# A change to a kernel

A Trainium2 kernel in raw Bass. Each change is traced through the code before it is run; then its result is given, and at the end why.

## The inputs

From the reference program:

~~~python
kernel_name = 'mk_seq_preln_d1_jaxref_r8_ea6a46'
_drawn_inputs = setup_inputs
def setup_inputs(seed: int=0):
    np.random.seed(seed)
    _w = jnp.asarray
    def _L0_attn_setup():
        import jax, jax.numpy as jnp
        import numpy as np
        NQ, NKV, HD, SW = (32, 8, 64, 64)
        QM = NQ // NKV
        def _rope_tables(L):
            inv_freq = (1.0 / 1024.0) ** jnp.linspace(0.0, 1.0, HD // 4)
            inv_freq = jnp.concatenate([inv_freq, jnp.zeros(HD // 4)])
            theta = jnp.arange(L, dtype=jnp.float32)[:, None] * inv_freq[None, :]
            return (jnp.cos(theta), jnp.sin(theta))
        def _apply_rope(x, cos, sin):
            x1, x2 = jnp.split(x, 2, axis=-1)
            return jnp.concatenate([x1 * cos + x2 * sin, -x1 * sin + x2 * cos], axis=-1)
        key = jax.random.key(seed)
        k1, k2, k3 = jax.random.split(key, 3)
        B, L, D = (1, 256, 256)
        x = jax.random.normal(k1, (B, L, D), jnp.float32)
        W_qkv = jax.random.normal(k2, (D, (NQ + 2 * NKV) * HD), jnp.float32) * 0.02
        W_out = jax.random.normal(k3, (NQ * HD, D), jnp.float32) * 0.02
        s = jnp.zeros((1, NKV, QM), jnp.float32)
        return {'x': x, 'W_qkv': W_qkv, 'W_out': W_out, 's': s}
    _L0_attn_in = _L0_attn_setup()
    def _L0_ffn_setup():
        import math
        import jax, jax.numpy as jnp
        import numpy as np
        NUM_EXPERTS = 8
        TOP_K = 2
        CAP_FACTOR = 1.25
        D_MODEL = 256
        D_HIDDEN = 1024
        B, S = (4, 256)
        key = jax.random.key(seed)
        ks = jax.random.split(key, 6)
        x = jax.random.normal(ks[0], (B, S, D_MODEL), dtype=jnp.float32)
        gating_w = jax.random.normal(ks[1], (D_MODEL, NUM_EXPERTS), dtype=jnp.float32) * (1.0 / math.sqrt(D_MODEL))
        w1 = jax.random.normal(ks[2], (NUM_EXPERTS, D_MODEL, D_HIDDEN), dtype=jnp.float32) * (1.0 / math.sqrt(D_MODEL))
        b1 = jnp.zeros((NUM_EXPERTS, D_HIDDEN), dtype=jnp.float32)
        w2 = jax.random.normal(ks[3], (NUM_EXPERTS, D_HIDDEN, D_MODEL), dtype=jnp.float32) * (1.0 / math.sqrt(D_HIDDEN))
        b2 = jnp.zeros((NUM_EXPERTS, D_MODEL), dtype=jnp.float32)
        return {'x': x, 'gating_w': gating_w, 'w1': w1, 'b1': b1, 'w2': w2, 'b2': b2}
    _L0_ffn_in = _L0_ffn_setup()
    _d = {'L0_attn_x': _L0_attn_in['x'], 'L0_attn_W_qkv': _L0_attn_in['W_qkv'], 'L0_attn_W_out': _L0_attn_in['W_out'], 'L0_attn_s': _L0_attn_in['s'], 'L0_ffn_gating_w': _L0_ffn_in['gating_w'], 'L0_ffn_w1': _L0_ffn_in['w1'], 'L0_ffn_b1': _L0_ffn_in['b1'], 'L0_ffn_w2': _L0_ffn_in['w2'], 'L0_ffn_b2': _L0_ffn_in['b2']}
    _x0 = _d['L0_attn_x']
    _d['L0_attn_x'] = jax.random.normal(jax.random.fold_in(jax.random.key(seed), 1), (4, 512, 256), dtype=_x0.dtype)
    del _x0
    return _d
def setup_inputs(seed=0):
    import zlib
    import numpy as np
    out = dict(_drawn_inputs(seed))
    spreads = {'L0_attn_s': (0.0, 0.1), 'L0_ffn_b1': (0.0, 0.1), 'L0_ffn_b2': (0.0, 0.1)}
    factors = {}
    for name, (base, spread) in spreads.items():
        noise = np.random.default_rng([zlib.crc32(name.encode()), seed]).standard_normal(out[name].shape)
        drawn = base * np.exp(spread * noise) if base else spread * noise
        out[name] = jnp.asarray(drawn.astype(out[name].dtype))
    for name, factor in factors.items():
        out[name] = (out[name] * factor).astype(out[name].dtype)
    return out
~~~

## The kernel

This version passes the check below. Parts that the changes do not touch are left out, as marked.

~~~python
from contextlib import ExitStack
import concourse.bass as bass
from concourse import mybir
from concourse.alu_op_type import AluOpType as ALU
F32 = mybir.dt.float32
F32R = mybir.dt.float32r
U32 = mybir.dt.uint32
ACT = mybir.ActivationFunctionType
AX = mybir.AxisListType.X
P = 128
B, L, D = 4, 512, 256
T = B * L
TILES = T // P
TPB = L // P
KC = D // P
NKV, QM, HD = 8, 4, 64
NQ = NKV * QM
GROUPS = B * NKV
BAND = 64
GW = QM * HD + 2 * HD
RH = HD // 4
PAIRS = QM // 2
UNITS = QM * TPB
E, HID, CAP, TOPK = 8, 1024, 640, 2
HC = HID // P
SLOTT = CAP // P
HALF = CAP // 2
EPS = 1e-5
SCALE = HD ** -0.5
MASKED = -3.0e38
NOWHERE = 1.0e6
ROW = D + 1 + E
RING = 8
BLK = 32
QUADS = P // BLK
BLOCKS = L // BLK
KV, Q01, Q23 = 0, 1, 2
CHUNKS = 3
def moe_layer(nc, x, w_qkv, w_out, sink, gate_w, w1, b1, w2, b2, rope, out):
    ctx = ExitStack()
    with ctx:
        slot_rows = nc.dram_tensor("slot_rows", (E * CAP, ROW), F32, kind="Internal").ap()
        v_rows = nc.dram_tensor("v_rows", (P, TPB * HD), F32, kind="Internal").ap()
        recip_rows = nc.dram_tensor("recip_rows", (P, BLK), F32, kind="Internal").ap()
        def sem(name):
            return ctx.enter_context(nc.semaphore(name))
        def sb(name, shape, dt=F32, c=ctx):
            return c.enter_context(nc.sbuf_tensor(name, shape, dt))
        banks = [ctx.enter_context(nc.psum_tensor(f"bank{i}", [P, 512], F32)) for i in range(8)]
        FFN2 = banks[3:8]
        PV, SCORE, PROJ = banks[0:4], banks[4:7], banks[7]
        SCORE_OF = [(1, 2), (0, 1), (2, 0), (1, 2), (0, 1), (2, 0), (1, 2), (1, 0)]
        LN_TILES = TILES - TPB
# ... lines 54 to 90 left out
        s_const = sem("s_const")
# ... lines 92 to 101 left out
        s_small_in = sem("s_small_in")
# ... lines 103 to 114 left out
        s_norm = sem("s_norm")
        s_norm_turned = sem("s_norm_turned")
        s_xT_hi = sem("s_xT_hi")
        s_xT_lo = sem("s_xT_lo")
        s_late = sem("s_late")
        s_turn = sem("s_turn")
        s_tile_in = [sem(f"s_tile_in{t}") for t in range(TPB)]
        s_proj = sem("s_proj")
        s_chunk_out = sem("s_chunk_out")
        s_swapped = [sem(f"s_swapped{i}") for i in range(CHUNKS)]
        s_rot = sem("s_rot")
        s_k_twice = sem("s_k_twice")
        s_v_turned = sem("s_v_turned")
# ... lines 128 to 164 left out
        s_scattered = sem("s_scattered")
# ... lines 166 to 193 left out
        MASK_W = 2 * L - P
        mask = sb("mask", [P, MASK_W], c=actx)
        rope_sb = sb("rope_sb", [P, 2, L], c=actx)
# ... lines 197 to 199 left out
        chunk_sb = [sb(f"chunk_sb{i}", [P, L], c=actx) for i in range(2)]
        swap_sb = [sb(f"swap_sb{i}", [P, L], c=actx) for i in range(2)]
        v_next = sb("v_next", [P, TPB, HD], c=actx)
        qk_st = [sb(f"qk_st{i}", [P, PAIRS + 1, L], c=actx) for i in range(2)]
# ... lines 204 to 206 left out
        probs_t = [sb(f"probs_t{i}", [P, BLOCKS, UNITS * BLK], c=actx) for i in range(2)]
# ... lines 208 to 212 left out
        recip = sb("recip", [P, BLK], c=actx)
        recip_t = sb("recip_t", [P, BLK], c=actx)
        recip_wide = sb("recip_wide", [P, QUADS, 2 * P], c=actx)
        heads_sb = sb("heads_sb", [P, QUADS, 2 * P], c=actx)
        ones, before = recip_wide[:, 0, 0:P], heads_sb[:, 0, 0:P]
        xn1 = y_sb[0][:, 0, :]
        actx.close()
        mctx = ExitStack()
        w1_raw = sb("w1_raw", [P, KC, HID], c=mctx)
        w2_raw = sb("w2_raw", [P, HC, D], c=mctx)
        b1_rows = sb("b1_rows", [E * HC, P], c=mctx)
        b1_sb = sb("b1_sb", [P, E, HC], c=mctx)
        b2_sb = sb("b2_sb", [P, E, D], c=mctx)
# ... lines 226 to 237 left out
        AHEAD = {
# ... lines 239 to 241 left out
        def start_ahead(eng, name):
            for s in AHEAD[name]:
                eng.sem_inc(s, 1)
        def later(n):
            return not isinstance(n, int) or n > 0
# ... lines 247 to 249 left out
        PROJ_AT = {-16: KV, -14: Q01, -6: Q23}
        CHUNK_OUT_AT = {-16: KV, -13: Q01, -5: Q23}
        TURN_V_AT, V_NEXT_AT = -8, -7
        ROT_AT = {-13: KV, -10: Q01, 2: Q23}
# ... lines 254 to 257 left out
        SINK_AT, DENOM_AT, RECIP_AT = 16, 17, 18
        HEADS_AT = {26: 0, 27: 1}
        Y_AT = {28: 0, 30: 1}
        RESIDUAL_AT = {29: 0, 31: 1}
        def head_tile(n):
            return 2 * (n // 8) + n % 2, n // 2 % TPB
# ... lines 264 to 278 left out
        STATS_AT = {16 + 1: 0, 16 + 3: 1, 16 + 5: 2, 16 + 7: 3}
        VAR_AT, STD_AT, RSTD_AT = 16 + 8, 16 + 9, 16 + 11
        TURN_X_AT = 32
        X2T_AT = {33: 0, 34: 1}
        NORM2_AT = {35: 0, 36: 1, 38: 2, 40: 3}
        IDS_AT, MEAN_PART_AT = 41, 42
        LOGITS_AT, CENTRE_AT, SCALE_AT = 48, 49, 50
        TOP_AT, SHIFT_AT, INDEX_AT, GATE_EXP_AT, ONEHOT_AT, CHOSEN_AT = 51, 52, 52, 53, 54, 55
        GATE_SUM_AT, GATES_AT, TOP_SUM_AT, WEIGHTS_AT = 56, 57, 58, 60
        COUNT_AT = 64
        PLACE_AT, PICK_AT, SLOT_AT, INDICES_AT = 65, 66, 68, 69
        SCATTER_AT = {75: 0, 76: 1, 78: 2, 91: 3, 92: 4, 94: 5, 107: 6, 108: 7}
        ROUTE_STEPS = 112
        def mean_part_of(eng):
            return eng.tensor_tensor(mean_part[:, :, :], mean_var[:, 0:TPB, 0].unsqueeze(2).broadcast_to([P, TPB, E]),
                                     gate_cols[:, :].unsqueeze(1).broadcast_to([P, TPB, E]), ALU.mult)
        def scale_logits(eng):
            return eng.tensor_tensor(logits[:, :, :], logits[:, :, :],
                                     rstd[:, 0:TPB].unsqueeze(2).broadcast_to([P, TPB, E]), ALU.mult)
        def shift_logits(eng):
            return eng.tensor_tensor(gates[:, :, :], logits[:, :, :],
                                     top_val[:, :, 0].unsqueeze(2).broadcast_to([P, TPB, E]), ALU.subtract)
        def mark_chosen(eng):
            return eng.tensor_tensor(chosen[:, :, :], onehot[:, :, 0, :].bitcast(F32),
                                     onehot[:, :, 1, :].bitcast(F32), ALU.add)
        def scale_gates(eng):
            return eng.tensor_tensor(gates[:, :, :], gates[:, :, :],
                                     gate_sum[:, :].unsqueeze(2).broadcast_to([P, TPB, E]), ALU.mult)
        def gates_of_chosen(eng):
            return eng.tensor_tensor(top_gates[:, :, :], gates[:, :, :], chosen[:, :, :], ALU.mult)
        def weights_of(eng):
            return eng.tensor_tensor(xn2[:, :, D + 1:ROW], gates[:, :, :],
                                     top_sum[:, :].unsqueeze(2).broadcast_to([P, TPB, E]), ALU.mult)
        def pick(eng):
            return eng.tensor_tensor(picked[:, :, :, :], onehot[:, :, :, :].bitcast(F32),
                                     prefix[:, :, :].unsqueeze(2).broadcast_to([P, TPB, TOPK, E]), ALU.mult)
        LATE_STATS_AT = {(b - 1) * UNITS + 3 + 2 * t: (b - 1) * TPB + t for b in range(1, B) for t in range(TPB)}
        LATE_VAR_AT, LATE_STD_AT, LATE_RSTD_AT = 2 * UNITS + 10, 2 * UNITS + 10, 2 * UNITS + 11
        LATE_PERIODS = [3, 4, 5, 6, 7, 8, 12, 13, 15, 16, 20, 21]
        LATE_NORM_AT = {p * UNITS + 6: i for i, p in enumerate(LATE_PERIODS)}
        LATE_TURN_AT = {p * UNITS + 12: i for i, p in enumerate(LATE_PERIODS)}
        LATE_HI_AT = {p * UNITS + 14: i for i, p in enumerate(LATE_PERIODS)}
        LATE_LO_AT = {p * UNITS + 15: i for i, p in enumerate(LATE_PERIODS)}
        def xT_part(n, part):
            b, t = divmod(n, TPB)
            return xcur[b % 2][:, part, :, t * P:(t + 1) * P]
        NORM_BANKS = banks[0:4]
        def norm_bank(n):
            return NORM_BANKS[n] if n < TPB else PV[3]
        def chunk_cols(c):
            return slice(QM * HD, GW) if c == KV else slice((c - Q01) * P, (c - Q01) * P + P)
        block = ctx.enter_context(nc.Block())
        @block.sync
        def _(sp):
            for t in range(TPB):
                sp.dma_start(x_sb[:, t, :], x_rows[:, t, :]).then_inc(s_tile_in[t], 16)
            QW, KW = NQ * HD, NKV * HD
            w_rows = w_qkv.rearrange("(c p) n -> p c n", p=P)
            def load_w(g, j):
                if later(g - 1):
                    sp.wait_ge(s_w_lo, g - 1)
                k = g % NKV
                sp.dma_start(w_raw[j][:, :, 0:QM * HD],
                             w_rows[:, :, bass.ds(k * (QM * HD), QM * HD)]).then_inc(s_w_in[j], 16)
                sp.dma_start(w_raw[j][:, :, QM * HD:QM * HD + HD],
                             w_rows[:, :, bass.ds(k * HD + QW, HD)]).then_inc(s_w_in[j], 16)
                sp.dma_start(w_raw[j][:, :, QM * HD + HD:GW],
                             w_rows[:, :, bass.ds(k * HD + (QW + KW), HD)]).then_inc(s_w_in[j], 16)
            def swap_halves(g, c):
                q = g * CHUNKS + c
                sp.wait_ge(s_chunk_out, q + 1)
                for base in (0,) if c == KV else (0, HD):
                    for to, of in ((0, HD // 2), (HD // 2, 0)):
                        sp.dma_start(swap_sb[q % 2][base + to:base + to + RH, :],
                                     chunk_sb[q % 2][base + of:base + of + RH, :]).then_inc(s_swapped[c], 16)
            def k_twice(g, j):
                sp.wait_ge(s_rot, g * CHUNKS + 1)
                sp.dma_start(qk_st[j][HD:P, PAIRS, :], qk_st[j][0:HD, PAIRS, :]).then_inc(s_k_twice, 16)
            def v_out(g):
                sp.wait_ge(s_v_next, g + 1)
                if g > 0:
                    sp.wait_ge(s_v_in[(g - 1) % 2], ((g - 1) // 2 + 1) * (16 * QUADS))
                sp.dma_start(v_rows, v_next[:, :, :].rearrange("p t d -> p (t d)")).then_inc(s_v_out, 16)
            def v_in(g, j):
                sp.wait_ge(s_v_out, g * 16 + 16)
                if later(g - 1):
                    sp.wait_ge(s_pv, g - 1 + 1)
                for a in range(QUADS):
                    sp.dma_start(v_quads[j][a * BLK:(a + 1) * BLK, :, :],
                                 v_rows.rearrange("(c j) n -> j c n", j=BLK)).then_inc(s_v_in[j], 16)
            def load_x(b):
                sp.dma_start(x_sb[:, b * TPB:(b + 1) * TPB, :],
                             x_rows[:, b * TPB:(b + 1) * TPB, :]).then_inc(s_x_in[b], 16)
            def load_wo(k):
                for p in range(PAIRS):
                    sp.dma_start(wo_sb[p * HD:(p + 1) * HD, 2 * k:2 * k + 2, :],
                                 w_out.rearrange("(k m d) n -> d k m n", m=QM, d=HD)[:, k, 2 * p:2 * p + 2, :]
                                 ).then_inc(s_wo_in, 16)
            def recip_out(g):
                sp.wait_ge(s_recip, g + 1)
                if g > 0:
                    sp.wait_ge(s_recip_in, g * 32)
                sp.dma_start(recip_rows, recip_t[:, :]).then_inc(s_recip_out, 16)
            def recip_spread(g):
                sp.wait_ge(s_recip_out, g * 16 + 16)
                if later(2 * g):
                    sp.wait_ge(s_heads, 2 * g + 1)
                for p in range(PAIRS):
                    sp.dma_start(recip_wide[p * HD:(p + 1) * HD, :, :].rearrange("p a (c i) -> p a c i", i=BLK),
                                 recip_rows.rearrange("(x a c) i -> x a c i", x=1, a=QUADS)[:, :, p * 8:p * 8 + 8, :]
                                 .broadcast_to([HD, QUADS, 8, BLK])).then_inc(s_recip_in, 16)
            load_w(0, 0)
            sp.dma_start(rope_sb[:, :, :], rope).then_inc(s_small_in, 16)
            sp.dma_start(sink_all[:, :], sink.rearrange("a k m -> a (k m)").partition_broadcast(P)
                         .rearrange("p a n -> p (a n)")).then_inc(s_sink_in, 16)
            sp.dma_start(gate_sb[:, :, :], gate_w.rearrange("(c p) e -> p c e", p=P)).then_inc(s_gate_in, 16)
            load_w(1, 1)
            sp.wait_ge(s_const, 2)
            swap_halves(0, KV)
            swap_halves(0, Q01)
            v_out(0)
            k_twice(0, 0)
            v_in(0, 0)
            swap_halves(0, Q23)
            load_x(1)
            load_w(2, 0)
            def zero_rows(e):
                sp.dma_start(slot_rows[e * CAP:(e + 1) * CAP, :].rearrange("(p j) d -> p j d", p=P),
                             x2T[:, 0:KC + 1, :].rearrange("p c d -> p (c d)")[:, 0:ROW].unsqueeze(1)
                             .broadcast_to([P, CAP // P, ROW])).then_inc(s_zero_rows, 16)
            def out_init(b):
                sp.wait_ge(s_residual, (b + 1) * 2 * NKV)
                sp.dma_start(out_rows[:, b * TPB:(b + 1) * TPB, :],
                             x_sb[:, b * TPB:(b + 1) * TPB, :]).then_inc(s_out_init, 16)
            for g in range(GROUPS - 1):
# ... lines 414 to 430 left out
                if g % NKV == 1 and g > NKV:
                    out_init(g // NKV - 1)
            sp.wait_ge(s_proj, GROUPS * CHUNKS)
            sp.dma_start(w1_raw[:, :, :], w1[0].rearrange("(c p) n -> p c n", p=P)).then_inc(s_w1_in, 16)
            sp.dma_start(w2_raw[:, :, :], w2[0].rearrange("(c p) n -> p c n", p=P)).then_inc(s_w2_in, 16)
# ... lines 436 to 441 left out
            sp.dma_start(b2_sb[:, :, :].rearrange("p e d -> p (e d)"),
                         b2.rearrange("(a e) d -> a (e d)", a=1).partition_broadcast(P)
                         .rearrange("p a n -> p (a n)")).then_inc(s_bias_in, 16)
            sp.wait_ge(s_scattered, 16 * TILES * TOPK)
            def slots_in(e):
                if e > 1:
                    sp.wait_ge(s_added, (e - 1) * SLOTT * 16)
                sp.dma_start(slots[e % 2][:, :, :], slot_rows[e * CAP:(e + 1) * CAP, :]
                             .rearrange("(p j) d -> p j d", j=SLOTT)).then_inc(s_slots_in[e % 2], 16)
# ... lines 451 to 461 left out
        def _(pool):
            steps = [0]
            def own(ins):
                steps[0] += 1
                ins.then_inc(s_pool, 1)
                pool.wait_ge(s_pool, steps[0])
            own(nc.gpsimd.memset(identity[:, :], 0.0))
            nc.gpsimd.affine_select(out=identity[:, :], in_=identity[:, :], compare_op=ALU.not_equal, fill=1.0,
                                    base=0, pattern=[[-1, P]], channel_multiplier=1).then_inc(s_const, 1)
            for buf in swap_sb:
                nc.gpsimd.memset(buf[:, :], 0.0)
            own(nc.gpsimd.memset(x2T[:, 0:KC + 1, :], 0.0))
            nc.gpsimd.memset(x2T[:, KC, 0:1].bitcast(U32), int(NOWHERE)).then_inc(s_const, 1)
            def split(g, j, half):
                pool.wait_ge(s_w_in[j], half * 48 + 48)
                if later(g - 1):
                    pool.wait_ge(s_proj, (g - 1) * CHUNKS)
                nc.gpsimd.tensor_copy(w_hi[j][:, :, :], w_raw[j][:, :, :]).then_inc(s_w_hi, 1)
                pool.wait_ge(s_w_hi, g + 1)
                if g == 0:
                    pool.wait_ge(s_norm, TPB)
                nc.gpsimd.tensor_tensor(w_lo[j][:, :, :], w_raw[j][:, :, :], w_hi[j][:, :, :].bitcast(F32),
                                        ALU.subtract).then_inc(s_w_lo, 1)
            nc.gpsimd.memset(ones[:, :], 1.0).then_inc(s_pool2, 1)
            nc.gpsimd.iota(iota8[:, :], pattern=[[1, E]], base=0, channel_multiplier=0)
            nc.gpsimd.iota(slot_base[:, :], pattern=[[CAP, E]], base=0, channel_multiplier=0,
                           allow_small_or_imprecise_dtypes=True)
            nc.gpsimd.memset(before[:, :], 1.0).then_inc(s_pool2, 1)
            pool.wait_ge(s_pool2, 2)
            nc.gpsimd.affine_select(out=before[:, :], in_=before[:, :], compare_op=ALU.is_gt, fill=0.0, base=0,
                                    pattern=[[1, P]], channel_multiplier=-1).then_inc(s_pool2, 1)
            nc.gpsimd.tensor_copy(ones_r[:, :], ones[:, :])
            pool.wait_ge(s_pool2, 3)
            nc.gpsimd.tensor_copy(before_r[:, :], before[:, :]).then_inc(s_const, 1)
            split(0, 0, 0)
            own(nc.gpsimd.memset(mask[:, :], MASKED))
            for a in range(QUADS):
                rows = mask[a * BLK:(a + 1) * BLK, :].rearrange("p (t c j) -> p t c j", c=QUADS, j=BLK)
                own(nc.gpsimd.affine_select(out=rows, in_=rows, compare_op=ALU.is_ge, fill=0.0,
                                            base=P * a + (TPB - 1) * BLK,
                                            pattern=[[-BLK, 2 * TPB - 1], [-P, QUADS], [-1, BLK]], channel_multiplier=1))
                own(nc.gpsimd.affine_select(out=rows, in_=rows, compare_op=ALU.is_ge, fill=0.0,
                                            base=BAND - 1 - (P * a + (TPB - 1) * BLK),
                                            pattern=[[BLK, 2 * TPB - 1], [P, QUADS], [1, BLK]], channel_multiplier=-1))
            pool.sem_inc(s_const, 1)
            before_group = steps[0]
            ROT_STEPS = 2
            def rotate(g, j, c):
                q = g * CHUNKS + c
                rows = slice(0, HD) if c == KV else slice(0, P)
                pool.wait_ge(s_chunk_out, q + 1)
                pool.wait_ge(s_swapped[c], (g + 1) * (32 if c == KV else 64))
                if c == KV and g > 1:
                    pool.wait_ge(s_scores, (g - 1) * UNITS)
                straight, swapped = chunk_sb[q % 2][rows, :], swap_sb[q % 2][rows, :]
                base = before_group + (q - CHUNKS) * ROT_STEPS
                nc.gpsimd.tensor_tensor(straight, straight, rope_sb[rows, 0, :], ALU.mult).then_inc(s_pool, 1)
                nc.gpsimd.tensor_tensor(swapped, swapped, rope_sb[rows, 1, :], ALU.mult).then_inc(s_pool, 1)
                pool.wait_ge(s_pool, base + 2)
                nc.gpsimd.tensor_tensor(qk_st[j][rows, PAIRS if c == KV else c - Q01, :], straight, swapped,
                                        ALU.add).then_inc(s_rot, 1)
            pool.wait_ge(s_small_in, 16)
            def pool_step(n, g, j):
                if n in ROT_AT and g > 0:
                    c = ROT_AT[n]
                    rotate(g, j, c)
                    if c == KV and g + 1 < GROUPS:
                        split(g + 1, 1 - j, (g + 1) // 2)
                if n in RESIDUAL_AT and g < GROUPS - 1:
# ... lines 531 to 535 left out
                    nc.gpsimd.tensor_tensor(x_sb[:, t:t + 2, :], x_sb[:, t:t + 2, :], y_sb[half][:, :, :],
                                            ALU.add).then_inc(s_residual, 1)
                if n == SINK_AT:
                    pool.wait_ge(s_neg_max, g * UNITS + UNITS)
                    nc.gpsimd.tensor_tensor(
                        sink_arg[:, :].rearrange("p (c t h) -> p c t h", c=PAIRS, h=2),
                        neg_max[j][:, :].rearrange("p (c t h) -> p c t h", c=PAIRS, h=2),
                        sink_all[:, (g % NKV) * QM:(g % NKV + 1) * QM].rearrange("p (c h) -> p c h", h=2).unsqueeze(2)
                        .broadcast_to([P, PAIRS, TPB, 2]), ALU.add).then_inc(s_sink_arg, 1)
                if n == DENOM_AT:
                    pool.wait_ge(s_probs, g * UNITS + UNITS)
                    pool.wait_ge(s_sink_exp, g + 1)
                    if later(g):
                        pool.wait_ge(s_recip, g)
                    nc.gpsimd.tensor_tensor(denom[:, :], sums[j][:, :], sink_exp[:, :], ALU.add).then_inc(s_denom, 1)
            def pool_route(r, b, last):
                if r == IDS_AT:
                    if b > 0:
                        pool.wait_ge(s_scattered, b * (16 * TPB * TOPK))
                    nc.gpsimd.iota(xn2[:, :, D:D + 1].bitcast(U32), pattern=[[P, TPB], [0, 1]], base=b * L,
                                   channel_multiplier=1).then_inc(s_ids, 1)
                if r == MEAN_PART_AT and not last:
                    pool.wait_ge(s_rstd, b + 1)
# ... lines 559 to 577 left out
                if r == PICK_AT and not last:
                    pool.wait_ge(s_place, b + 1)
                    pick(nc.gpsimd).then_inc(s_picked, 1)
                    nc.gpsimd.tensor_tensor(slot_base[:, :], slot_base[:, :], batch_total[:, :],
                                            ALU.add).then_inc(s_slot_base, 1)
                if r in SCATTER_AT:
                    c = SCATTER_AT[r]
# ... lines 585 to 589 left out
                    if c % TOPK == 0:
                        pool.wait_ge(s_norm2, b * TPB + c // TOPK + 1)
                    nc.gpsimd.indirect_dma_start(
                        slot_rows, bass.IndirectOffsetOnAxis(ap=scatter_idx[:, c:c + 1], axis=0),
                        xn2[:, c // TOPK, :], None, bounds_check=E * CAP - 1, oob_is_err=False).then_inc(s_scattered, 16)
            split(1, 1, 0)
            all_periods(pool, pool_step, pool_route, lambda m: None)
            def add_rows(e):
                pool.wait_ge(s_out_init, 16 * B)
                if e > 0:
                    pool.wait_ge(s_added, e * SLOTT * 16)
                for s in range(SLOTT):
                    pool.wait_ge(s_weighted, e * SLOTT + s + 1)
                    nc.gpsimd.indirect_dma_start(
                        out_tokens, bass.IndirectOffsetOnAxis(ap=slots[e % 2][:, s, D:D + 1].bitcast(U32), axis=0),
                        expert_sb[:, s, :], None, bounds_check=T - 1, oob_is_err=False,
                        compute_op=ALU.add).then_inc(s_added, 16)
# ... lines 607 to 621 left out
            def root(n):
                act.wait_ge(s_var, n + 1)
                nc.scalar.activation(std[:, 0:(TPB, LN_TILES)[n]], var_eps[:, 0:(TPB, LN_TILES)[n]],
                                     ACT.Sqrt).then_inc(s_std, 1)
            def norm_hi(n):
                act.wait_ge(s_norm_turned, n + 1)
                if n // TPB > 1:
                    act.wait_ge(s_proj, (n // TPB - 1) * NKV * CHUNKS)
                nc.scalar.activation(xT_part(n, 0), norm_bank(n)[:, 0:D].rearrange("p (c q) -> p c q", c=KC),
                                     ACT.Copy).then_inc(s_xT_hi, 1)
            def chunk_out(g, c):
                q = g * CHUNKS + c
                act.wait_ge(s_proj, q + 1)
                if q > 1:
                    act.wait_ge(s_rot, q - 1)
                if c == Q23:
                    act.wait_ge(s_v_turned, g + 1)
                nc.scalar.activation(chunk_sb[q % 2][:, :].rearrange("p (c a i) -> p a c i", a=QUADS, i=BLK),
                                     PROJ[:, :].rearrange("p (a c i) -> p a c i", a=QUADS, i=BLK),
                                     ACT.Copy).then_inc(s_chunk_out, 1)
            def v_copy(g):
                act.wait_ge(s_v_turned, g + 1)
                if g > 0:
                    act.wait_ge(s_v_out, g * 16)
                nc.scalar.activation(v_next[:, :, :], PROJ[:, 0:TPB * HD].rearrange("p (c d) -> p c d", d=HD),
                                     ACT.Copy).then_inc(s_v_next, 1)
# ... lines 648 to 680 left out
            def act_ahead(m):
                if m == LATE_STD_AT:
                    root(1)
                if m in LATE_NORM_AT:
                    i = LATE_NORM_AT[m]
                    act.wait_ge(s_late, 1)
                    act.wait_ge(s_residual, 2 * (LATE_PERIODS[i] - 2) + 1)
                    nc.scalar.activation(xn1, x_sb[:, TPB + i, :], ACT.Identity,
                                         bias=bias_late[:, i:i + 1], scale=rstd_late[:, i:i + 1]).then_inc(s_norm, 1)
                if m in LATE_HI_AT:
                    norm_hi(TPB + LATE_HI_AT[m])
            X2T_LAST = max(X2T_AT)
            def norm2(b, t):
                if t == 0:
                    act.wait_ge(s_rstd, b + 1)
                    if later(b):
                        act.wait_ge(s_scattered, b * (16 * TPB * TOPK))
                nc.scalar.activation(xn2[:, t, 0:D], x_sb[:, b * TPB + t, :], ACT.Identity,
                                     bias=norm_bias[:, t:t + 1], scale=rstd[:, t:t + 1]).then_inc(s_norm2, 1)
# ... lines 700 to 724 left out
            def w1_split(e):
                act.wait_ge(s_w1_in, e * 16 + 16)
                if later(e):
                    act.wait_ge(s_hidden, e * HC)
                nc.scalar.activation(w1_hi[:, :, :], w1_raw[:, :, :], ACT.Copy).then_inc(s_w1_hi, 1)
            def w2_split(e):
                act.wait_ge(s_w2_in, e * 16 + 16)
                if e > 1:
                    act.wait_ge(s_expert, (e - 1) * SLOTT)
                nc.scalar.activation(w2_hi[e % 2][:, :, :], w2_raw[:, :, :], ACT.Copy).then_inc(s_w2_hi, 1)
            def slots_split(e):
                for c in range(3):
                    act.wait_ge(s_slots_turned, e * 3 + (c + 1))
                    n0, n1 = c * 512, min(KC * CAP, c * 512 + 512)
                    nc.scalar.activation(slots_hi[:, n0:n1], banks[c][:, 0:n1 - n0],
                                         ACT.Copy).then_inc(s_slots_hi, 1)
            def relus(e):
                for c in range(HC):
                    n = e * HC + c
                    act.wait_ge(s_hidden, n + 1)
                    if later(n - 1):
                        act.wait_ge(s_hidden_lo, n - 1)
                    for half in range(2):
                        ins = nc.scalar.activation(hidden[c % 2][:, half * HALF:(half + 1) * HALF],
                                                   banks[4 + 2 * (c % 2) + half][:, 0:HALF], ACT.Relu,
                                                   bias=b1_sb[:, e, c:c + 1])
                    ins.then_inc(s_relu, 1)
            def weigh(e):
                for s in range(SLOTT):
                    act.wait_ge(s_expert_sb, e * SLOTT + s + 1)
                    nc.scalar.activation(expert_sb[:, s, :], expert_sb[:, s, :], ACT.Copy,
                                         scale=slots[e % 2][:, s, D + 1 + e:D + 2 + e]).then_inc(s_weighted, 1)
# ... lines 757 to 767 left out
        def _(dve):
            start_ahead(dve, "dve")
            ln_steps, route_steps = [0], [0]
            def ln(ins):
                ln_steps[0] += 1
                ins.then_inc(s_ln, 1)
                dve.wait_ge(s_ln, ln_steps[0])
            def var_of(tiles):
                nc.vector.tensor_scalar(var_eps[:, 0:tiles], mean_var[:, 0:tiles, 1], EPS, None, ALU.add).then_inc(s_var, 1)
            def rstd_of(n, tiles):
                dve.wait_ge(s_std, n + 1)
                ln(nc.vector.reciprocal(rstd0[:, 0:tiles], std[:, 0:tiles]))
                ln(nc.vector.tensor_tensor(newton[:, 0:tiles], rstd0[:, 0:tiles], rstd0[:, 0:tiles], ALU.mult))
                ln(nc.vector.tensor_tensor(newton[:, 0:tiles], newton[:, 0:tiles], var_eps[:, 0:tiles], ALU.mult))
                ln(nc.vector.tensor_scalar(newton[:, 0:tiles], newton[:, 0:tiles], -0.5, 1.5, ALU.mult, ALU.add))
                ln(nc.vector.tensor_tensor(rstd[:, 0:tiles], rstd0[:, 0:tiles], newton[:, 0:tiles], ALU.mult))
            def layernorm(n, first, tiles):
                for t in range(tiles):
                    dve.wait_ge(s_tile_in[t], 16)
                    ln(nc.vector.bn_stats(stats[:, t, :], x_sb[:, first + t, :]))
                    ln(nc.vector.bn_aggr(mean_var[:, t, :], stats[:, t, :]))
                var_of(tiles)
                rstd_of(n, tiles)
            def normalise(n, t):
                nc.vector.tensor_scalar(xn2[:, n % TPB, 0:D], x_sb[:, n, :], mean_var[:, t, 0:1],
                                        rstd[:, t:t + 1], ALU.subtract, ALU.mult).then_inc(s_norm, 1)
            def norm_lo(n):
                dve.wait_ge(s_xT_hi, n + 1)
                nc.vector.tensor_tensor(xT_part(n, 1), norm_bank(n)[:, 0:D].rearrange("p (c q) -> p c q", c=KC),
                                        xT_part(n, 0).bitcast(F32), ALU.subtract).then_inc(s_xT_lo, 1)
            def dve_step(n, g, j):
                if 0 <= n < UNITS:
                    U = g * UNITS + n
                    h, t = head_tile(n)
                    dve.wait_ge(s_scores, U + 1)
                    nc.vector.tensor_tensor_reduce(
                        probs[n % RING][:, :], SCORE[SCORE_OF[n // 2][n % 2]][:, :], mask[:, L - P - t * P:2 * L - P - t * P], -SCALE,
                        sink_neg[:, (g % NKV) * QM + h:(g % NKV) * QM + h + 1], ALU.add, ALU.min, neg_max[j][:, n:n + 1]).then_inc(s_neg_max, 1)
                u = n - 3
                if 0 <= u < UNITS and u % 2 == 0:
# ... lines 808 to 838 left out
                if n in RESIDUAL_AT and g == GROUPS - 1:
# ... lines 840 to 843 left out
                    nc.vector.tensor_tensor(x_sb[:, t:t + 2, :], x_sb[:, t:t + 2, :],
                                            PV[half][:, :].rearrange("p (t d) -> p t d", t=2),
                                            ALU.add).then_inc(s_residual, 1)
            nc.vector.memset(recip[:, :], 0.0)
            layernorm(0, 0, TPB)
            for n in range(TPB):
                normalise(n, n)
            for n in range(TPB):
                norm_lo(n)
            def rotate(c):
                rows = slice(0, HD) if c == KV else slice(0, P)
                dve.wait_ge(s_chunk_out, c + 1)
                dve.wait_ge(s_swapped[c], 32 if c == KV else 64)
                straight, swapped = chunk_sb[c % 2][rows, :], swap_sb[c % 2][rows, :]
                nc.vector.tensor_tensor(straight, straight, rope_sb[rows, 0, :], ALU.mult).then_inc(s_turn, 1)
                nc.vector.tensor_tensor(swapped, swapped, rope_sb[rows, 1, :], ALU.mult).then_inc(s_turn, 1)
                dve.wait_ge(s_turn, 2 * c + 2)
                nc.vector.tensor_tensor(qk_st[0][rows, PAIRS if c == KV else c - Q01, :], straight, swapped,
                                        ALU.add).then_inc(s_rot, 1)
            dve.wait_ge(s_sink_in, 16)
            nc.vector.tensor_scalar(sink_neg[:, :], sink_all[:, :], -1.0, None, ALU.mult).then_inc(s_sink, 1)
            dve.wait_ge(s_sink, 1)
            def dve_route(r, b, last):
                def step(ins):
                    route_steps[0] += 1
                    ins.then_inc(s_route, 1)
                    dve.wait_ge(s_route, route_steps[0])
# ... lines 871 to 879 left out
                if r == RSTD_AT:
                    rstd_of(b + 2, TPB)
                    nc.vector.scalar_tensor_tensor(norm_bias[:, :], mean_var[:, 0:TPB, 0], -1.0, rstd[:, 0:TPB],
                                                   ALU.mult, ALU.mult).then_inc(s_rstd, 1)
                if r == MEAN_PART_AT and last:
                    dve.wait_ge(s_rstd, b + 1)
                    mean_part_of(nc.vector).then_inc(s_mean_part, 1)
                if r == CENTRE_AT:
                    dve.wait_ge(s_logits, b + 1)
                    dve.wait_ge(s_mean_part, b + 1)
                    nc.vector.tensor_tensor(logits[:, :, :], PV[2][:, 0:TPB * E].rearrange("p (t e) -> p t e", e=E),
                                            mean_part[:, :, :], ALU.subtract).then_inc(s_centred, 1)
                if r == SCALE_AT and last:
                    dve.wait_ge(s_centred, b + 1)
# ... lines 894 to 932 left out
                if r == WEIGHTS_AT and last:
                    if later(b):
                        dve.wait_ge(s_scattered, b * (16 * TPB * TOPK))
                    dve.wait_ge(s_top_inv, b + 1)
                    weights_of(nc.vector).then_inc(s_weights, 1)
                if r == PLACE_AT:
                    dve.wait_ge(s_prefix, b + 1)
                    if b == 0:
                        dve.wait_ge(s_const, 4)
                    else:
                        dve.wait_ge(s_slot_base, b)
                    ins = nc.vector.tensor_tensor(prefix[:, :, :], PV[3][:, 0:TPB * E].rearrange("p (t e) -> p t e", e=E),
                                                  slot_base[:, :].unsqueeze(1).broadcast_to([P, TPB, E]), ALU.add)
                    if not last:
                        step(ins)
                        ins = nc.vector.tensor_reduce(batch_total[:, :], PV[3][:, TPB * E:2 * TPB * E]
# ... lines 949 to 951 left out
                    dve.wait_ge(s_place, b + 1)
                    pick(nc.vector).then_inc(s_picked, 1)
                if r == SLOT_AT:
                    dve.wait_ge(s_picked, b + 1)
                    step(nc.vector.tensor_reduce(slot_f[:, :, :], picked[:, :, :, :], AX, ALU.add))
                if r == INDICES_AT:
                    step(nc.vector.tensor_tensor(full[:, :, :], slot_f[:, :, :], slot_end[:, :, :], ALU.is_ge))
                    nc.vector.scalar_tensor_tensor(scatter_idx[:, :].rearrange("p (t c) -> p t c", c=TOPK),
                                                   full[:, :, :], NOWHERE, slot_f[:, :, :],
                                                   ALU.mult, ALU.add).then_inc(s_routed, 1)
            dve.wait_ge(s_gate_cols, 1)
            nc.vector.tensor_copy(gate_cols[:, :], PV[2][:, 0:E])
            dve.wait_ge(s_small_in, 16)
            rotate(KV)
            rotate(Q01)
            rotate(Q23)
            dve.wait_ge(s_const, 4)
            def dve_ahead(m):
                if m in LATE_STATS_AT:
                    i = LATE_STATS_AT[m]
                    dve.wait_ge(s_x_in[1 + i // TPB], 16)
                    ln(nc.vector.bn_stats(stats[:, i, :], x_sb[:, TPB + i, :]))
                    ln(nc.vector.bn_aggr(mean_var[:, i, :], stats[:, i, :]))
                if m == LATE_VAR_AT:
                    var_of(LN_TILES)
                if m == LATE_RSTD_AT:
                    rstd_of(1, LN_TILES)
                    nc.vector.scalar_tensor_tensor(bias_late[:, :], mean_var[:, :, 0], -1.0, rstd[:, :],
                                                   ALU.mult, ALU.mult)
                    nc.vector.tensor_copy(rstd_late[:, :], rstd[:, :]).then_inc(s_late, 1)
                if m in LATE_LO_AT:
                    norm_lo(TPB + LATE_LO_AT[m])
            all_periods(dve, dve_step, dve_route, dve_ahead)
            def slots_split(e):
                for c in range(3):
                    n0, n1 = c * 512, min(KC * CAP, c * 512 + 512)
                    dve.wait_ge(s_slots_hi, e * 3 + (c + 1))
                    nc.vector.tensor_tensor(slots_lo[:, n0:n1], banks[c][:, 0:n1 - n0],
                                            slots_hi[:, n0:n1].bitcast(F32), ALU.subtract).then_inc(s_slots_lo, 1)
            def hidden_split(e):
                if later(e):
                    dve.wait_ge(s_expert, e * SLOTT)
                for c in range(HC):
                    n = e * HC + c
                    dve.wait_ge(s_relu, n + 1)
                    nc.vector.tensor_copy(hidden_hi[:, c, :], hidden[c % 2][:, :]).then_inc(s_hidden_hi, 1)
                    dve.wait_ge(s_hidden_hi, n + 1)
                    nc.vector.tensor_tensor(hidden_lo[:, c, :], hidden[c % 2][:, :],
                                            hidden_hi[:, c, :].bitcast(F32), ALU.subtract).then_inc(s_hidden_lo, 1)
            def rows_out(e):
                if later(e):
                    dve.wait_ge(s_added, e * SLOTT * 16)
                for s in range(SLOTT):
                    dve.wait_ge(s_expert, e * SLOTT + (s + 1))
                    nc.vector.tensor_tensor(expert_sb[:, s, :], FFN2[s][:, 0:D],
                                            b2_sb[:, e, :], ALU.add).then_inc(s_expert_sb, 1)
            slots_split(0)
            hidden_split(0)
# ... lines 1010 to 1015 left out
        def _(pe):
            start_ahead(pe, "pe")
            pe.wait_ge(s_const, 2)
            def turn_norm(n):
                pe.wait_ge(s_norm, n + 1)
                for kc in range(KC):
                    ins = nc.tensor.transpose(norm_bank(n)[:, kc * P:(kc + 1) * P],
                                              xn2[:, n, kc * P:(kc + 1) * P] if n < TPB else xn1[:, kc * P:(kc + 1) * P],
                                              identity[:, :])
                ins.then_inc(s_norm_turned, 1)
            def pe_ahead(m):
                if m in LATE_TURN_AT:
                    pe.wait_ge(s_heads, 2 * (m // UNITS) + 1)
                    turn_norm(TPB + LATE_TURN_AT[m])
# ... lines 1030 to 1043 left out
            def turn_v(g):
                pe.wait_ge(s_chunk_out, g * CHUNKS + Q01 + 1)
                for c in range(TPB):
                    ins = nc.tensor.transpose(PROJ[:, c * HD:(c + 1) * HD],
                                              chunk_sb[(g * CHUNKS + KV) % 2][HD:P, c * P:(c + 1) * P],
                                              identity[HD:P, HD:P])
                ins.then_inc(s_v_turned, 1)
            def pe_step(n, g, j):
                if 0 <= n < UNITS and n % 2 == 0:
                    h, t = head_tile(n)
                    U = g * UNITS + n
# ... lines 1055 to 1159 left out
            def turn_slots(e):
                pe.wait_ge(s_slots_in[e % 2], (e // 2) * 16 + 16)
                if later(e):
                    pe.wait_ge(s_slots_lo, e * 3)
                    pe.wait_ge(s_hidden, e * HC)
                for m in range(KC * SLOTT):
                    kc, s = divmod(m, SLOTT)
                    ins = nc.tensor.transpose(banks[m // 4][:, (m % 4) * P:(m % 4 + 1) * P],
                                              slots[e % 2][:, s, kc * P:(kc + 1) * P], identity[:, :])
                    if m % 4 == 3 or m == KC * SLOTT - 1:
                        ins.then_inc(s_slots_turned, 1)
# ... lines 1171 to 1188 left out
            def to_rows(e):
                pe.wait_ge(s_w2_lo, e + 1)
                W2X = [(hidden_hi, w2_hi[e % 2]), (hidden_hi, w2_lo[e % 2]), (hidden_lo, w2_hi[e % 2])]
                for s in range(SLOTT):
                    for c in range(HC):
                        if s == 0:
                            pe.wait_ge(s_hidden_lo, e * HC + (c + 1))
                        for m, (a, w) in enumerate(W2X):
                            ins = nc.tensor.matmul(FFN2[s][:, 0:D], a[:, c, s * P:(s + 1) * P], w[:, c, :],
                                                   start=(c == 0 and m == 0), stop=(c == HC - 1 and m == 2))
                    ins.then_inc(s_expert, 1)
# ... lines 1200 to 1219 left out
_INS = ["L0_attn_x", "L0_attn_W_qkv", "L0_attn_W_out", "L0_attn_s", "L0_ffn_gating_w",
        "L0_ffn_w1", "L0_ffn_b1", "L0_ffn_w2", "L0_ffn_b2"]
def kernel(**inputs):
# ... lines 1223 to 1227 left out
    for name in _INS:
        a = np.ascontiguousarray(inputs[name])
        arrays[f"in_{name}"] = a
        args.append(nc.dram_tensor(f"in_{name}", a.shape, F32, kind="ExternalInput").ap())
    arrays["rope"] = rope_tables()
    args.append(nc.dram_tensor("rope", arrays["rope"].shape, F32, kind="ExternalInput").ap())
    args.append(nc.dram_tensor("out", (B, L, D), F32, kind="ExternalOutput").ap())
# ... lines 1235 to 1238 left out
~~~

## The check

Each version is built for the chip and then run in the instruction-level simulator with its race detector on. The run must end, and the outputs must be finite and agree with the reference within bounds. A version can fail by a data race, a semaphore race, a deadlock, NaN or inf, wrong values, a read of memory that it has not written, or a refusal by the build. The simulator fills memory that was never written with NaN and refuses most reads of bytes that still belong to an earlier tile.

## Change 1, to the kernel above

~~~diff
--- before.py
+++ after.py
@@ -118,6 +118,8 @@
         s_xT_lo = sem("s_xT_lo")
         s_late = sem("s_late")
         s_turn = sem("s_turn")
+        s_ahead = sem("s_ahead")
+        s_mask = sem("s_mask")
         s_tile_in = [sem(f"s_tile_in{t}") for t in range(TPB)]
         s_proj = sem("s_proj")
         s_chunk_out = sem("s_chunk_out")
@@ -216,6 +218,7 @@
         heads_sb = sb("heads_sb", [P, QUADS, 2 * P], c=actx)
         ones, before = recip_wide[:, 0, 0:P], heads_sb[:, 0, 0:P]
         xn1 = y_sb[0][:, 0, :]
+        mask_ge = probs_t[1][:, 0:2, :].rearrange("p b q -> p (b q)")[:, 0:MASK_W]
         actx.close()
         mctx = ExitStack()
         w1_raw = sb("w1_raw", [P, KC, HID], c=mctx)
@@ -284,7 +287,7 @@
         IDS_AT, MEAN_PART_AT = 41, 42
         LOGITS_AT, CENTRE_AT, SCALE_AT = 48, 49, 50
         TOP_AT, SHIFT_AT, INDEX_AT, GATE_EXP_AT, ONEHOT_AT, CHOSEN_AT = 51, 52, 52, 53, 54, 55
-        GATE_SUM_AT, GATES_AT, TOP_SUM_AT, WEIGHTS_AT = 56, 57, 58, 60
+        GATE_SUM_AT, GATES_AT, TOP_SUM_AT, WEIGHTS_AT = 56, 58, 62, 70
         COUNT_AT = 64
         PLACE_AT, PICK_AT, SLOT_AT, INDICES_AT = 65, 66, 68, 69
         SCATTER_AT = {75: 0, 76: 1, 78: 2, 91: 3, 92: 4, 94: 5, 107: 6, 108: 7}
@@ -393,13 +396,8 @@
                          .rearrange("p a n -> p (a n)")).then_inc(s_sink_in, 16)
             sp.dma_start(gate_sb[:, :, :], gate_w.rearrange("(c p) e -> p c e", p=P)).then_inc(s_gate_in, 16)
             load_w(1, 1)
-            sp.wait_ge(s_const, 2)
-            swap_halves(0, KV)
-            swap_halves(0, Q01)
             v_out(0)
-            k_twice(0, 0)
             v_in(0, 0)
-            swap_halves(0, Q23)
             load_x(1)
             load_w(2, 0)
             def zero_rows(e):
@@ -482,6 +480,12 @@
                     pool.wait_ge(s_norm, TPB)
                 nc.gpsimd.tensor_tensor(w_lo[j][:, :, :], w_raw[j][:, :, :], w_hi[j][:, :, :].bitcast(F32),
                                         ALU.subtract).then_inc(s_w_lo, 1)
+            pool.wait_ge(s_const, 2)
+            for a in range(QUADS):
+                own(nc.gpsimd.iota(mask[a * BLK:(a + 1) * BLK, :].rearrange("p (t c j) -> p t c j", c=QUADS, j=BLK),
+                                   pattern=[[-BLK, 2 * TPB - 1], [-P, QUADS], [-1, BLK]], base=P * a + (TPB - 1) * BLK,
+                                   channel_multiplier=1, allow_small_or_imprecise_dtypes=True))
+            pool.sem_inc(s_ahead, 1)
             nc.gpsimd.memset(ones[:, :], 1.0).then_inc(s_pool2, 1)
             nc.gpsimd.iota(iota8[:, :], pattern=[[1, E]], base=0, channel_multiplier=0)
             nc.gpsimd.iota(slot_base[:, :], pattern=[[CAP, E]], base=0, channel_multiplier=0,
@@ -494,23 +498,13 @@
             pool.wait_ge(s_pool2, 3)
             nc.gpsimd.tensor_copy(before_r[:, :], before[:, :]).then_inc(s_const, 1)
             split(0, 0, 0)
-            own(nc.gpsimd.memset(mask[:, :], MASKED))
-            for a in range(QUADS):
-                rows = mask[a * BLK:(a + 1) * BLK, :].rearrange("p (t c j) -> p t c j", c=QUADS, j=BLK)
-                own(nc.gpsimd.affine_select(out=rows, in_=rows, compare_op=ALU.is_ge, fill=0.0,
-                                            base=P * a + (TPB - 1) * BLK,
-                                            pattern=[[-BLK, 2 * TPB - 1], [-P, QUADS], [-1, BLK]], channel_multiplier=1))
-                own(nc.gpsimd.affine_select(out=rows, in_=rows, compare_op=ALU.is_ge, fill=0.0,
-                                            base=BAND - 1 - (P * a + (TPB - 1) * BLK),
-                                            pattern=[[BLK, 2 * TPB - 1], [P, QUADS], [1, BLK]], channel_multiplier=-1))
-            pool.sem_inc(s_const, 1)
             before_group = steps[0]
             ROT_STEPS = 2
             def rotate(g, j, c):
                 q = g * CHUNKS + c
                 rows = slice(0, HD) if c == KV else slice(0, P)
                 pool.wait_ge(s_chunk_out, q + 1)
-                pool.wait_ge(s_swapped[c], (g + 1) * (32 if c == KV else 64))
+                pool.wait_ge(s_swapped[c], g * (32 if c == KV else 64))
                 if c == KV and g > 1:
                     pool.wait_ge(s_scores, (g - 1) * UNITS)
                 straight, swapped = chunk_sb[q % 2][rows, :], swap_sb[q % 2][rows, :]
@@ -853,13 +847,20 @@
             def rotate(c):
                 rows = slice(0, HD) if c == KV else slice(0, P)
                 dve.wait_ge(s_chunk_out, c + 1)
-                dve.wait_ge(s_swapped[c], 32 if c == KV else 64)
-                straight, swapped = chunk_sb[c % 2][rows, :], swap_sb[c % 2][rows, :]
-                nc.vector.tensor_tensor(straight, straight, rope_sb[rows, 0, :], ALU.mult).then_inc(s_turn, 1)
-                nc.vector.tensor_tensor(swapped, swapped, rope_sb[rows, 1, :], ALU.mult).then_inc(s_turn, 1)
+                chunk, turned = chunk_sb[c % 2], swap_sb[c % 2]
+                for h in range(0, rows.stop, HD):
+                    for to, of in ((h, h + HD // 2), (h + HD // 2, h)):
+                        ins = nc.vector.tensor_tensor(turned[to:to + HD // 2, :], chunk[of:of + HD // 2, :],
+                                                      rope_sb[of:of + HD // 2, 1, :], ALU.mult)
+                ins.then_inc(s_turn, 1)
+                dve.wait_ge(s_turn, 2 * c + 1)
+                nc.vector.tensor_tensor(chunk[rows, :], chunk[rows, :], rope_sb[rows, 0, :], ALU.mult).then_inc(s_turn, 1)
                 dve.wait_ge(s_turn, 2 * c + 2)
-                nc.vector.tensor_tensor(qk_st[0][rows, PAIRS if c == KV else c - Q01, :], straight, swapped,
-                                        ALU.add).then_inc(s_rot, 1)
+                if c == KV:
+                    nc.vector.tensor_tensor(qk_st[0][HD:P, PAIRS, :], chunk[rows, :], turned[rows, :],
+                                            ALU.subtract).then_inc(s_k_twice, 16)
+                nc.vector.tensor_tensor(qk_st[0][rows, PAIRS if c == KV else c - Q01, :], chunk[rows, :],
+                                        turned[rows, :], ALU.subtract).then_inc(s_rot, 1)
             dve.wait_ge(s_sink_in, 16)
             nc.vector.tensor_scalar(sink_neg[:, :], sink_all[:, :], -1.0, None, ALU.mult).then_inc(s_sink, 1)
             dve.wait_ge(s_sink, 1)
@@ -937,9 +938,7 @@
                     weights_of(nc.vector).then_inc(s_weights, 1)
                 if r == PLACE_AT:
                     dve.wait_ge(s_prefix, b + 1)
-                    if b == 0:
-                        dve.wait_ge(s_const, 4)
-                    else:
+                    if b > 0:
                         dve.wait_ge(s_slot_base, b)
                     ins = nc.vector.tensor_tensor(prefix[:, :, :], PV[3][:, 0:TPB * E].rearrange("p (t e) -> p t e", e=E),
                                                   slot_base[:, :].unsqueeze(1).broadcast_to([P, TPB, E]), ALU.add)
@@ -959,14 +958,22 @@
                     nc.vector.scalar_tensor_tensor(scatter_idx[:, :].rearrange("p (t c) -> p t c", c=TOPK),
                                                    full[:, :, :], NOWHERE, slot_f[:, :, :],
                                                    ALU.mult, ALU.add).then_inc(s_routed, 1)
+            dve.wait_ge(s_ahead, 1)
+            nc.vector.tensor_scalar(mask_ge[:, :], mask[:, :], 0.0, MASKED, ALU.is_ge, ALU.mult).then_inc(s_mask, 1)
+            dve.wait_ge(s_mask, 1)
+            nc.vector.scalar_tensor_tensor(mask[:, :], mask[:, :], float(BAND), mask_ge[:, :],
+                                           ALU.is_lt, ALU.mult).then_inc(s_mask, 1)
+            dve.wait_ge(s_small_in, 16)
+            dve.wait_ge(s_const, 2)
+            rotate(KV)
+            rotate(Q01)
             dve.wait_ge(s_gate_cols, 1)
             nc.vector.tensor_copy(gate_cols[:, :], PV[2][:, 0:E])
-            dve.wait_ge(s_small_in, 16)
-            rotate(KV)
-            rotate(Q01)
-            rotate(Q23)
-            dve.wait_ge(s_const, 4)
+            dve.wait_ge(s_mask, 2)
+            dve.wait_ge(s_const, 3)
             def dve_ahead(m):
+                if m == 4:
+                    rotate(Q23)
                 if m in LATE_STATS_AT:
                     i = LATE_STATS_AT[m]
                     dve.wait_ge(s_x_in[1 + i // TPB], 16)
~~~

### Trace

1. The diff, in its order.
 - New semaphores `s_ahead`, `s_mask`.
 - `mask_ge` is a view of the first two blocks of `probs_t[1]`.
 - `GATES_AT`, `TOP_SUM_AT`, `WEIGHTS_AT` become 58, 62, 70.
 - SP loses the wait on `s_const`, three `swap_halves(0, …)` and `k_twice(0, 0)`.
 - Pool builds `mask` with four `iota`s and raises `s_ahead`. The memset, the `affine_select`s and the fourth `s_const` increment go.
 - Pool `rotate` waits for `g * 32` or `g * 64` on `s_swapped[c]`.
 - DVE `rotate` does the half swap itself and writes both K copies, raising `s_k_twice` by 16.
 - `PLACE_AT` drops `s_const` 4 for b = 0.
 - DVE finishes the mask, rotates KV and Q01, then copies `gate_cols`. `rotate(Q23)` moves to `dve_ahead` at m = 4.

2. Does `mask_ge` fit, and is it free? `probs_t[1]` holds 16 blocks of UNITS*BLK = 512 per partition. Two blocks are 1024 floats and MASK_W is 2*512-128 = 896. The write and the read of `mask_ge` are both on DVE, with `s_mask` 1 between them, and `s_mask` 2 is waited for before the periods begin. DVE is in order, so its later writes of group 1 follow.

3. Mask values. The iota gives v = p + P*a + 96 - 32t - 128c - j, the expression of the removed first select. First op: (v >= 0) * MASKED. Second: (v < 64) * that. The old second select kept MASKED where 63 - v >= 0, the same set for integers. Outside it stands 0 or -0. Each iota goes through `own`, and `s_ahead` is raised after the fourth wait, so DVE reads finished data. The view `mask[a*BLK:…]` has 7*4*32 = 896 columns. The mask agrees.

4. Rotation values. For the old upper half, out[0] = x1*cos + x2*rope[0,1]. Now it is x1*cos - x2*rope[32,1]. The reference has +sin for the first half and -sin for the second, so rope[32,1] = -sin and the result is the same. Rows 16 to 31 of each half have theta 0, sin 0, and yield zeros, which keeps the unswapped rows of `swap_sb` finite for later groups. Inputs `chunk[of:…]` and `rope_sb[of:…]` start in the same quadrant; the hang that the Trainium skill describes on its VectorE page needs different ones. The final subtracts read `chunk[rows]` and `turned[rows]`, both from partition 0.

5. Are the in-place steps ordered? Four multiplies (two for KV), the last raises `s_turn` to 2c+1, DVE waits, then multiplies `chunk` by cos and waits for 2c+2. For c = 0: 1, 2; c = 1: 3, 4; c = 2: 5, 6. All consistent. `turn_v(0)` reads `chunk_sb[0][HD:P]`, while KV writes rows 0 to 63 only, so they are disjoint.

6. `s_k_twice`: 16 from DVE before the first `s_rot` increment, later 16 per DMA. `k_twice(1, 1)` waits for `s_rot` 4, so it comes after KV of group 0. The totals are unchanged. `s_swapped[c]` now lacks group 0's share: for g = 1, KV 32 = one group of 2 DMAs, Q chunks 64 = 4 DMAs. It matches `g * 32` and `g * 64`.

7. Initialisation of `swap_sb`: the Pool memsets precede `own(memset x2T)` and the `s_const` 2 increment. DVE waits for `s_const` 2 before `rotate(KV)`. For `PLACE_AT` at b = 0, `slot_base` is written before the third `s_const` increment, and DVE waits for 3 before its periods. That is enough on the printed lines.

8. Route constants: weights at 70 precede the first scatter at 75, and the gates, top sum and weights stay in that order. Parts of `pool_route`, `dve_route` and `act_route` are left out; nothing printed conflicts.

9. Who raises `s_rot`, and in what order? Group 0: KV and Q01 on DVE before the periods give 1 and 2. Q23 on DVE now comes at m = 4, after `dve_step` for n = 0 to 3 at least. Pool raises it for group 1: `ROT_AT` -13 for KV, which is step 3 of group 0's period, then -10 for Q01 at step 6. Is Pool's first increment ordered after DVE's Q23?

10. Pool `rotate(1, 1, KV)`, q = 3, waits for `s_chunk_out` 4 and `s_swapped[KV]` 32; `g > 1` is false, so there is no `s_scores` wait. `chunk_out(1, KV)` waits for `s_proj` 4 and `s_rot` q-1 = 2. `swap_halves(1, KV)` waits for `s_chunk_out` 4. The value 2 is reached by KV and Q01 alone. No printed wait in this chain names Q23.

11. Could an earlier path have ordered them? Before the change Q23 stood in front of every `s_neg_max` increment on DVE, so any path through unit 0's `s_neg_max` carried it. Now `s_neg_max` 1 to 4 are raised before Q23, so such a path carries nothing. `act_step`, `pe_step` and `all_periods` are partly left out, so which path ordered it before cannot be named.

12. Who waits on the ambiguous value? `chunk_out(1, Q01)`, q = 4, placed by `CHUNK_OUT_AT` -13 at step 3, executes `act.wait_ge(s_rot, 3)` and writes `chunk_sb[0]`. Value 3 is meant to be Q23 of group 0, which reads and rewrites `chunk_sb[0]` (c = 2, c % 2 = 0). But KV and Q01 (2) plus Pool's KV of group 1 also make 3. Then ACT may overwrite `chunk_sb[0]` while DVE has yet to rotate Q23.

13. Is the deadlock side real? DVE reaches m = 4 after `s_scores` 5. Score banks free on DVE's reductions, and Pool's increment can also release ACT, so no certain cycle shows.

14. Weighing. The mask, rotation algebra and counts hold. The fault is `s_rot`: two engines increment it, and a wait for 3 can be met by either DVE's Q23 or Pool's group 1 KV. The overwrite of `chunk_sb[0]` is the consequence and would show as a data race. The ambiguous wait itself comes first, so a semaphore race is the forecast. The doubt left is an unseen wait in the omitted step code.

Verdict before the run: it fails with a semaphore race (chance of passing: 27 in 100).

### Result

The version failed with a data race.

~~~text
RaceCondition: Single-core race (core 0)
WRITE(chunk_sb0) without proper synchronization with prior op READ(chunk_sb0) which is DVE instruction #52, but this WRITE is only synchronized with DVE instructions through #46.
Prior Instruction I-5215 : DVE TensorTensor wait:S[s_chunk_out]>=3 out=[dt.float32@swap_sb0_set:[[512, 32], [1, 512]]] in=[dt.float32@chunk_sb0_set+16384:[[512, 32], [1, 512]], dt.float32@rope_sb_set+33280:[[1024, 32], [1, 512]]] op=AluOpType.mult 
Current Instruction I-2850 : ACT Activation wait:S[s_rot]>=3 out=[dt.float32@chunk_sb0_set:[[512, 128], [32, 4], [128, 4], [1, 32]]] in=[dt.float32@bank7_set:[[512, 128], [1, 512]], 0, 1, 0] func=ActivationFunctionType.Copy  update:S[s_chunk_out]++1
~~~

## Trying a fix

Steps 9 to 12 found it: ACT's `s_rot` wait for 3, I-2850, can count Pool's group 1 KV in place of Q23, whose first multiply is DVE #52. ACT is ordered only through #46. Pool must wait for Q23; this also orders `k_twice(1, 1)`.

~~~diff
--- before.py
+++ after.py
@@ -506,4 +506,6 @@
                 pool.wait_ge(s_chunk_out, q + 1)
                 pool.wait_ge(s_swapped[c], g * (32 if c == KV else 64))
+                if c == KV and g == 1:
+                    pool.wait_ge(s_rot, CHUNKS)
                 if c == KV and g > 1:
                     pool.wait_ge(s_scores, (g - 1) * UNITS)
~~~

While Pool waits, only DVE can raise `s_rot`, so 3 means KV, Q01 and Q23 of group 0, and Pool's increments follow. The totals do not change. The new risk is a cycle: Pool and ACT stand at step 3 until DVE reaches m = 4. The message names the DVE read as prior to the ACT write, which speaks against it. Left-out step code and the moved route constants may still hide a fault. Chance of passing: 77 in 100.

The patched version failed with a data race.

~~~text
RaceCondition: Single-core race (core 0)
WRITE(scatter_idx) without proper synchronization with prior op READ(scatter_idx) that updates s_scattered to 272, but this WRITE only waited on s_scattered >= 256.
Prior Instruction I-2444 :  PL DMACopy out=[dt.float32@slot_rows_set:[[265, 5120], [1, 265]]] in=[dt.float32@xn2_set:[[1060, 128], [1, 265]], dt.uint32@scatter_idx_set:[[8, 128], [1, 1]], R[Pool_val_5119_2442]] queue=qPoolDynamic mode=Copy oob_is_err=False cce_op=AluOpType.bypass single_packet=False ant_dge_precooked=False  update:S[s_scattered]+=16
[cut]
~~~

### A second try, on top of the first

The `chunk_sb0` race is gone; a second fault that it hid now shows. A batch's scatters raise `s_scattered` by 16 * 4 * 2 = 128, so 272 is the first scatter of b = 2, and the racing write waited only for 256. The record of that write is cut, but `scatter_idx` is next written at `INDICES_AT` of b = 3, the last batch. It needs 3 * 128 = 384. For the last batch DVE has that wait under `WEIGHTS_AT`, which the change moved from 60 to 70, behind `INDICES_AT` 69. In earlier batches DVE waits for Pool's pick at 66, behind Pool's own wait at `IDS_AT` 41; the last pick is on DVE. The repair puts the wait before the last index write and keeps 70. The `xn2` write of `weights_of` keeps its own wait.

~~~diff
--- before.py
+++ after.py
@@ -957,4 +957,6 @@
                     step(nc.vector.tensor_reduce(slot_f[:, :, :], picked[:, :, :, :], AX, ALU.add))
                 if r == INDICES_AT:
+                    if last and later(b):
+                        dve.wait_ge(s_scattered, b * (16 * TPB * TOPK))
                     step(nc.vector.tensor_tensor(full[:, :, :], slot_f[:, :, :], slot_end[:, :, :], ALU.is_ge))
                     nc.vector.scalar_tensor_tensor(scatter_idx[:, :].rearrange("p (t c) -> p t c", c=TOPK),
~~~

The count is 384 for b = 3, every scatter of the first three batches and none of the last. The last batch's scatters need the indices, so their increments follow this wait. Pool issues the awaited scatters without anything from the last indices, and DVE held the same wait at 60 before, so no cycle is likely. What remains is a further hidden fault in left-out route lines, around gates or sums that moved with the constants. Chance of passing: 82 in 100.

The patched version passed the check.

The run confirms both waits together; the second was not tested without the first, and the patched version was not run on a chip. The patch cures both faults and keeps `rotate(Q23)` at m = 4 and `WEIGHTS_AT` 70. The first wait orders more than the fault needs: Pool's two group 1 KV multiplies wait too, though they touch neither buffer of Q23. By the printed code a wait just before the add that raises `s_rot` would do.

The first try says too much of `k_twice(1, 1)`: group 0 gives `s_rot` at most 3, so a count of 4 held Pool's group 1 KV before the patch too. In the second try the record of the racing write was cut and parts of the route steps are left out. That it is the last batch's index write is read from the printed lines, and the pass bears it out.

## Why change 1 failed

A wait for a count is sure of the increments it means only where every other increment that could make up the count is ordered after the wait, or after those it means; this comes from the code and the first message. Before the change `rotate(Q23)` stood in front of the periods on DVE.

The runs showed a second rule: a wait also guards what its engine does after it, so moving a step takes that guard along. At 60, DVE's `s_scattered` wait stood before the last index write.

On a chip the engines run in parallel and synchronise only by semaphores, as the Trainium skill's architecture overview states. Q23 could be rotated from group 1's data there; not run.

The trace in hindsight. Step 12 found the first cause. Step 14 chose the wrong class: "The ambiguous wait itself comes first, so a semaphore race is the forecast". It assumed, without support, that the checker objects to the count before the memory. The same step said the overwrite "would show as a data race", and with nothing ordering the pair it already was one.

Step 8 closed too soon with "nothing printed conflicts". It checked the weights against the first scatter at 75, but not the wait that moves with them past `INDICES_AT`. The first try's run bore that fault out, and the patched version passed with the wait put back.

Step 2 took group 1's writes of `probs_t[1]` to be DVE's, which no printed line shows. Step 11's count of `s_neg_max` before Q23 and step 13's `s_scores` 5 depend on `all_periods`, which is left out.

To carry over. When work that raises a semaphore shared by several engines is moved, recount each wait on it with the other engines' next increments included. Where the early wake-up guards a buffer that is still in use, name the unordered pair: that is a data race, and here it was reported as one. When a step that holds a wait is moved, check what else that wait guarded.
